# A change to a kernel

A Trainium2 kernel in raw Bass. Each change is traced through the code before it is run; then its result is given, and at the end why.

## The kernel

This version passes the check below.

~~~python
from contextlib import ExitStack
import concourse.bass as bass
from concourse import mybir
F32 = mybir.dt.float32
I32 = mybir.dt.int32
U32 = mybir.dt.uint32
ALU = mybir.AluOpType
ACT = mybir.ActivationFunctionType
P = 128
NF = 27
QUADS = 4
QW = P // QUADS
GRP = 4
GROUPS = [(f, min(GRP, NF - f)) for f in range(0, NF, GRP)]
STEPS = 4
BLOCKS = [(u, min(STEPS * u + STEPS - 1, NF - 1)) for u in range((NF + STEPS - 1) // STEPS)]
BASE = [sum(w for _, w in BLOCKS[:u]) for u in range(len(BLOCKS))]
PAIRS = sum(w for _, w in BLOCKS)
ROWS_PER_BUFFER = 2
def dlrm_tower(nc, dense_ctx, ids, tables, w1, b1, w2, b2, w3, out):
    B, ND = dense_ctx.shape
    TILES = B // P
    H1, H2 = w2.shape
    C1, C2 = H1 // P, H2 // P
    K1 = PAIRS + ND + 1
    NG = len(GROUPS)
    NGV = (NG + 1) // 2
    NGA = NG // 2
    NB = len(BLOCKS)
    JH = QW // 2
    with ExitStack() as ctx:
        def sb(name, shape, dt=F32):
            return ctx.enter_context(nc.sbuf_tensor(name, shape, dt))
        def ps(name, shape):
            return ctx.enter_context(nc.psum_tensor(name, shape, F32))
        def sem(name):
            return ctx.enter_context(nc.semaphore(name))
        idx = sb("idx", [P, TILES, NF], I32)
        ident = sb("ident", [P, P])
        rows = sb("rows", [P, ROWS_PER_BUFFER, NF, P])
        feats = sb("feats", [P, P * NF + QW - NF])
        dots = sb("dots", [P, NB * STEPS, QW])
        turned = sb("turned", [P, QUADS, K1])
        pairs = sb("pairs", [K1, STEPS, P])
        wz = sb("wz", [K1, STEPS, H1])
        w2s = sb("w2s", [P, C1, H2])
        w3s = sb("w3s", [P, C2])
        b2s = sb("b2s", [P, C2])
        h1 = sb("h1", [P, C1, P])
        h2 = sb("h2", [P, C2, P])
        y = sb("y", [1, B])
        turn_ps = ps("turn_ps", [P, 2, GRP, P])
        dots_ps = ps("dots_ps", [P, 2, 512])
        turned_ps = ps("turned_ps", [P, 2, STEPS, P])
        pairs_ps = ps("pairs_ps", [P, 2, STEPS, P])
        h1_ps = turned_ps
        h2_ps = pairs_ps
        y_ps = turned_ps[0:1, 0, 0, :]
        ids_in = sem("ids_in")
        ident_zero = sem("ident_zero")
        ident_done = sem("ident_done")
        blank_zero = sem("blank_zero")
        blank_done = sem("blank_done")
        ones_done = sem("ones_done")
        weights_in = sem("weights_in")
        dense_in = sem("dense_in")
        rows_in = [[sem(f"rows_in_{p}_{g}") for g in range(NG)] for p in range(2)]
        rows_used = [sem(f"rows_used_{p}") for p in range(2)]
        feats_dve = sem("feats_dve")
        feats_act = sem("feats_act")
        dots_done = sem("dots_done")
        dots_dve = sem("dots_dve")
        dots_act = sem("dots_act")
        turned_done = sem("turned_done")
        turned_dve = sem("turned_dve")
        turned_act = sem("turned_act")
        pairs_done = sem("pairs_done")
        pairs_dve = sem("pairs_dve")
        pairs_act = sem("pairs_act")
        h1_done = sem("h1_done")
        h1_dve = sem("h1_dve")
        h1_act = sem("h1_act")
        h2_done = sem("h2_done")
        h2_dve = sem("h2_dve")
        h2_act = sem("h2_act")
        y_done = sem("y_done")
        y_copied = sem("y_copied")
        out_done = sem("out_done")
        feats_bf = feats[:, 0:P * NF].rearrange("p (b f) -> p f b", f=NF)
        n_weight_dmas = (NF - 1) + 2 + 3
        block = ctx.enter_context(nc.Block())
        def lift(eng, copy, done, t, g):
            f, n = GROUPS[g]
            if g < 2 and t > 0:
                eng.wait_ge(dots_done, 2 * t)
            copy(feats_bf[:, f:f + n, :], turn_ps[:, g % 2, 0:n, :]).then_inc(done, 1)
        def move_dots(eng, copy, done, t, h):
            eng.wait_ge(dots_done, 2 * t + h + 1)
            if t > 0:
                eng.wait_ge(turned_done, 2 * t)
            src = dots_ps[:, h, 0:JH * NF].rearrange("p (j m) -> p m j", m=NF)
            copy(dots[:, 0:NF, JH * h:JH * h + JH], src).then_inc(done, 1)
        def move_turned(eng, copy, done, t, h):
            eng.wait_ge(turned_done, 2 * t + h + 1)
            if t > 0:
                eng.wait_ge(pairs_done, t)
            for u, w in BLOCKS[STEPS * h:STEPS * h + STEPS]:
                src = turned_ps[:, h, u % STEPS, :].rearrange("p (q n) -> p q n", q=QUADS)
                last = copy(turned[:, :, BASE[u]:BASE[u] + w], src[:, :, 0:w])
            last.then_inc(done, 1)
        def move_pairs(eng, copy, done, t, h):
            eng.wait_ge(pairs_done, t + 1)
            if t > 0:
                eng.wait_ge(h1_done, 2 * t)
            src = pairs_ps[0:K1, h, 0:2, :].rearrange("k q (v j) -> k v q j", v=STEPS)
            dst = pairs[:, :, 2 * h * QW:(2 * h + 2) * QW].rearrange("k v (q j) -> k v q j", q=2)
            copy(dst, src).then_inc(done, 1)
        @block.sync
        def _(sp):
            sp.dma_start(idx[:], ids.rearrange("(t p) f -> p t f", p=P)).then_inc(ids_in, 16)
            sp.wait_ge(blank_done, 1)
            for m in range(1, NF):
                u, v = m // STEPS, m % STEPS
                first = m * (m - 1) // 2
                sp.dma_start(wz[BASE[u]:BASE[u] + m, v, :], w1[first:first + m, :]).then_inc(weights_in, 16)
            first = NF * (NF - 1) // 2
            sp.dma_start(wz[PAIRS:PAIRS + ND, 0, :], w1[first:first + ND, :]).then_inc(weights_in, 16)
            sp.dma_start(wz[PAIRS + ND:K1, 0, :], b1.rearrange("(a h) -> a h", a=1)).then_inc(weights_in, 16)
            sp.dma_start(w2s[:], w2.rearrange("(c p) h -> p c h", p=P)).then_inc(weights_in, 16)
            with nc.allow_non_contiguous_dma(reason="256 words each, once"):
                sp.dma_start(w3s[:], w3.rearrange("(c p) o -> p (c o)", p=P)).then_inc(weights_in, 16)
                sp.dma_start(b2s[:], b2.rearrange("(c p) -> p c", p=P)).then_inc(weights_in, 16)
            sp.wait_ge(ones_done, 1)
            dense = dense_ctx.rearrange("(t q j) e -> t j q e", q=QUADS, j=QW)
            for t in range(TILES):
                if t > 0:
                    sp.wait_ge(pairs_done, t)
                sp.dma_start(turned[0:QW, :, PAIRS:PAIRS + ND],
                             dense[t]).then_inc(dense_in, 16)
            sp.wait_ge(y_copied, TILES)
            sp.dma_start(out.rearrange("b o -> o b"), y[:]).then_inc(out_done, 16)
            sp.wait_ge(out_done, 16)
        @block.gpsimd
        def _(pool):
            nc.gpsimd.memset(ident[:], 0.0).then_inc(ident_zero, 1)
            pool.wait_ge(ident_zero, 1)
            nc.gpsimd.affine_select(out=ident[:], in_=ident[:], compare_op=ALU.not_equal, fill=1.0, base=0,
                                    pattern=[[-1, P]], channel_multiplier=1).then_inc(ident_done, 1)
            pool.wait_ge(ids_in, 16)
            for t in range(TILES):
                i, p = t // 2, t % 2
                if i > 0:
                    pool.wait_ge(rows_used[p], NG * i)
                for g, (f0, n) in enumerate(GROUPS):
                    for f in range(f0, f0 + n):
                        nc.gpsimd.indirect_dma_start(
                            rows[:, p, f, :], None, tables[f],
                            bass.IndirectOffsetOnAxis(ap=idx[:, t, f:f + 1].bitcast(U32), axis=0),
                        ).then_inc(rows_in[p][g], 16)
        @block.tensor
        def _(pe):
            def turn(t):
                i, p = t // 2, t % 2
                for g, (f, n) in enumerate(GROUPS):
                    pe.wait_ge(rows_in[p][g], (i + 1) * (16 * n))
                    lifted = NGV * t + g // 2 if g % 2 == 0 else NGA * t + g // 2
                    if lifted > 0:
                        pe.wait_ge((feats_dve, feats_act)[g % 2], lifted)
                    for k in range(n):
                        last = nc.tensor.transpose(turn_ps[:, g % 2, k, :], rows[:, p, f + k, :], ident[:])
                    last.then_inc(rows_used[p], 1)
            def gram(t):
                pe.wait_ge(feats_dve, NGV * (t + 1))
                pe.wait_ge(feats_act, NGA * (t + 1))
                for h in range(2):
                    if t > 0:
                        pe.wait_ge((dots_dve, dots_act)[h], t)
                    for j in range(JH * h, JH * h + JH):
                        at = (j - JH * h) * NF
                        for q in range(QUADS):
                            b = (q * QW + j) * NF
                            last = nc.tensor.matmul(dots_ps[q * QW:(q + 1) * QW, h, at:at + NF],
                                                    feats[:, b:b + QW], feats[:, b:b + NF], start=True, stop=True)
                    last.then_inc(dots_done, 1)
            def pair(t):
                pe.wait_ge(dots_dve, t + 1)
                pe.wait_ge(dots_act, t + 1)
                for h in range(2):
                    if h == 0 and t > 0:
                        pe.wait_ge(y_copied, t)
                    for u, _ in BLOCKS[STEPS * h:STEPS * h + STEPS]:
                        src = dots[:, STEPS * u:STEPS * u + STEPS, :].rearrange("p v j -> p (v j)")
                        last = nc.tensor.transpose(turned_ps[:, h, u % STEPS, :], src, ident[:])
                    last.then_inc(turned_done, 1)
                pe.wait_ge(turned_dve, t + 1)
                pe.wait_ge(turned_act, t + 1)
                pe.wait_ge(dense_in, (t + 1) * 16)
                for q in range(QUADS):
                    last = nc.tensor.transpose(pairs_ps[0:K1, q // 2, q % 2, :], turned[:, q, :], ident[:])
                last.then_inc(pairs_done, 1)
            def top(t):
                pe.wait_ge(pairs_dve, t + 1)
                pe.wait_ge(pairs_act, t + 1)
                for c in range(C1):
                    for v in range(STEPS):
                        k = K1 if v == 0 else PAIRS
                        last = nc.tensor.matmul(h1_ps[:, c // (C1 // 2), c % (C1 // 2), :], wz[0:k, v, c * P:(c + 1) * P], pairs[0:k, v, :],
                                                start=(v == 0), stop=(v == STEPS - 1))
                    if (c + 1) % (C1 // 2) == 0:
                        last.then_inc(h1_done, 1)
                pe.wait_ge(h1_dve, t + 1)
                pe.wait_ge(h1_act, t + 1)
                for c in range(C2):
                    for k in range(C1):
                        last = nc.tensor.matmul(h2_ps[:, c, 0, :], w2s[:, k, c * P:(c + 1) * P], h1[:, k, :],
                                                start=(k == 0), stop=(k == C1 - 1))
                    last.then_inc(h2_done, 1)
                pe.wait_ge(h2_dve, t + 1)
                pe.wait_ge(h2_act, t + 1)
                for k in range(C2):
                    last = nc.tensor.matmul(y_ps, w3s[:, k:k + 1], h2[:, k, :], start=(k == 0), stop=(k == C2 - 1))
                last.then_inc(y_done, 1)
            pe.wait_ge(ident_done, 1)
            pe.wait_ge(blank_done, 1)
            pe.wait_ge(ones_done, 1)
            for t in range(TILES):
                turn(t)
                gram(t)
                pair(t)
                if t == 0:
                    pe.wait_ge(weights_in, 16 * n_weight_dmas)
                top(t)
        @block.vector
        def _(dve):
            nc.vector.memset(feats[:, P * NF:], 0.0)
            nc.vector.memset(dots[:, NF:, :], 0.0)
            nc.vector.memset(turned[:, :, PAIRS:], 0.0).then_inc(blank_zero, 1)
            nc.vector.memset(wz[:], 0.0).then_inc(blank_done, 1)
            dve.wait_ge(blank_zero, 1)
            nc.vector.memset(turned[0:QW, :, PAIRS + ND:], 1.0).then_inc(ones_done, 1)
            for i in range(TILES // 2):
                for p in range(2):
                    t = 2 * i + p
                    for g in range(0, NG, 2):
                        dve.wait_ge(rows_used[p], NG * i + g + 1)
                        lift(dve, nc.vector.tensor_copy, feats_dve, t, g)
                    move_dots(dve, nc.vector.tensor_copy, dots_dve, t, 0)
                    move_turned(dve, nc.vector.tensor_copy, turned_dve, t, 0)
                    move_pairs(dve, nc.vector.tensor_copy, pairs_dve, t, 0)
                    dve.wait_ge(h1_done, 2 * t + 1)
                    if t > 0:
                        dve.wait_ge(h2_done, 2 * t)
                    nc.vector.tensor_scalar_max(h1[:, 0:C1 // 2, :], h1_ps[:, 0, 0:C1 // 2, :], 0.0).then_inc(h1_dve, 1)
                    dve.wait_ge(h2_done, 2 * t + 1)
                    if t > 0:
                        dve.wait_ge(y_done, t)
                    nc.vector.tensor_scalar(h2[:, 0, :], h2_ps[:, 0, 0, :], b2s[:, 0:1], 0.0,
                                            ALU.add, ALU.max).then_inc(h2_dve, 1)
                    dve.wait_ge(y_done, t + 1)
                    nc.vector.tensor_copy(y[:, bass.ts(t, P)], y_ps).then_inc(y_copied, 1)
        @block.scalar
        def _(act):
            act.wait_ge(weights_in, 16 * n_weight_dmas)
            for i in range(TILES // 2):
                for p in range(2):
                    t = 2 * i + p
                    for g in range(1, NG, 2):
                        act.wait_ge(rows_used[p], NG * i + g + 1)
                        lift(act, nc.scalar.copy, feats_act, t, g)
                    move_dots(act, nc.scalar.copy, dots_act, t, 1)
                    move_turned(act, nc.scalar.copy, turned_act, t, 1)
                    move_pairs(act, nc.scalar.copy, pairs_act, t, 1)
                    act.wait_ge(h1_done, 2 * t + 2)
                    if t > 0:
                        act.wait_ge(h2_done, 2 * t)
                    nc.scalar.activation(h1[:, C1 // 2:, :], h1_ps[:, 1, 0:C1 // 2, :], ACT.Relu).then_inc(h1_act, 1)
                    act.wait_ge(h2_done, 2 * t + 2)
                    if t > 0:
                        act.wait_ge(y_done, t)
                    nc.scalar.activation(h2[:, 1, :], h2_ps[:, 1, 0, :], ACT.Relu,
                                         bias=b2s[:, 1:2]).then_inc(h2_act, 1)
def kernel(**inputs):
    import numpy as np
    import concourse.bacc as bacc
    from concourse.bass_utils import run_bass_kernel_spmd
    nc = bacc.Bacc("TRN2", target_bir_lowering=False, num_devices=1)
    arrays, dram = {}, {}
    for name, a in inputs.items():
        a = np.ascontiguousarray(a)
        arrays[f"in_{name}_dram"] = a
        dram[name] = nc.dram_tensor(f"in_{name}_dram", a.shape, mybir.dt.from_np(a.dtype), kind="ExternalInput").ap()
    batch = inputs["ids"].shape[0]
    out = nc.dram_tensor("out_0_dram", (batch, 1), F32, kind="ExternalOutput").ap()
    dlrm_tower(nc, dram["dense_ctx"], dram["ids"], [dram[f"tbl_{f}"] for f in range(NF)], dram["W_top1"],
               dram["b_top1"], dram["W_top2"], dram["b_top2"], dram["W_top3"], out)
    r = run_bass_kernel_spmd(nc, [arrays], core_ids=[0])
    return r.results[0]["out_0_dram"]
~~~

## The check

Each version is built for the chip and then run in the instruction-level simulator with its race detector on. The run must end, and the outputs must be finite and agree with the reference within bounds. A version can fail by a data race, a semaphore race, a deadlock, NaN or inf, wrong values, a read of memory that it has not written, or a refusal by the build. The simulator fills memory that was never written with NaN and refuses most reads of bytes that still belong to an earlier tile.

## Change 1, to the kernel above

~~~diff
--- before.py
+++ after.py
@@ -2,32 +2,42 @@
 import concourse.bass as bass
 from concourse import mybir
 F32 = mybir.dt.float32
+F16 = mybir.dt.float16
+BF16 = mybir.dt.bfloat16
 I32 = mybir.dt.int32
 U32 = mybir.dt.uint32
 ALU = mybir.AluOpType
 ACT = mybir.ActivationFunctionType
 P = 128
 NF = 27
+SELECTED = [0, 4, 6, 10, 22, 24, 26]
+GATHERED = [f for f in range(NF) if f not in SELECTED]
+ORDER = GATHERED + SELECTED
+NS = len(SELECTED)
+NGA = len(GATHERED)
+RP = 125
+RP_EVEN = 112
 QUADS = 4
 QW = P // QUADS
 GRP = 4
-GROUPS = [(f, min(GRP, NF - f)) for f in range(0, NF, GRP)]
+GROUPS = [(f, min(GRP, NGA - f)) for f in range(0, NGA, GRP)]
+NG = len(GROUPS)
+EARLY = 2 * NG
 STEPS = 4
 BLOCKS = [(u, min(STEPS * u + STEPS - 1, NF - 1)) for u in range((NF + STEPS - 1) // STEPS)]
-BASE = [sum(w for _, w in BLOCKS[:u]) for u in range(len(BLOCKS))]
+NB = len(BLOCKS)
+BASE = [sum(w for _, w in BLOCKS[:u]) for u in range(NB)]
 PAIRS = sum(w for _, w in BLOCKS)
-ROWS_PER_BUFFER = 2
-def dlrm_tower(nc, dense_ctx, ids, tables, w1, b1, w2, b2, w3, out):
+JH = QW // 2
+PARTS = 3
+def dlrm_tower(nc, dense_ctx, ids, tables, w1_steps, w2, b2, w3, out):
     B, ND = dense_ctx.shape
     TILES = B // P
     H1, H2 = w2.shape
     C1, C2 = H1 // P, H2 // P
     K1 = PAIRS + ND + 1
-    NG = len(GROUPS)
-    NGV = (NG + 1) // 2
-    NGA = NG // 2
-    NB = len(BLOCKS)
-    JH = QW // 2
+    CH = [tables[f].shape[0] // RP for f in SELECTED]
+    CMAX = max(CH)
     with ExitStack() as ctx:
         def sb(name, shape, dt=F32):
             return ctx.enter_context(nc.sbuf_tensor(name, shape, dt))
@@ -37,12 +47,19 @@
             return ctx.enter_context(nc.semaphore(name))
         idx = sb("idx", [P, TILES, NF], I32)
         ident = sb("ident", [P, P])
-        rows = sb("rows", [P, ROWS_PER_BUFFER, NF, P])
-        feats = sb("feats", [P, P * NF + QW - NF])
+        ident16 = sb("ident16", [P, P], F16)
+        row_no_int = {c: sb(f"row_no_int_{c}", [P, c], I32) for c in sorted(set(CH))}
+        row_no = {c: sb(f"row_no_{c}", [P, c]) for c in row_no_int}
+        wide_ids = sb("wide_ids", [P, 2, TILES, P], F16)
+        stage = sb("stage", [P, 3, CMAX * P])
+        part = sb("part", [P, 2, PARTS, CMAX * P], BF16)
+        hot = sb("hot", [P, 2, CMAX, B], BF16)
+        rows = sb("rows", [P, TILES, NGA, P])
+        feats = sb("feats", [P, B * NF + QW - NF])
         dots = sb("dots", [P, NB * STEPS, QW])
         turned = sb("turned", [P, QUADS, K1])
         pairs = sb("pairs", [K1, STEPS, P])
-        wz = sb("wz", [K1, STEPS, H1])
+        w1s = sb("w1s", [K1, STEPS, H1])
         w2s = sb("w2s", [P, C1, H2])
         w3s = sb("w3s", [P, C2])
         b2s = sb("b2s", [P, C2])
@@ -56,16 +73,30 @@
         h1_ps = turned_ps
         h2_ps = pairs_ps
         y_ps = turned_ps[0:1, 0, 0, :]
+        wide_ps = [turned_ps[:, k].rearrange("p a b -> p (a b)").bitcast(F16)[:, 0:B] for k in range(2)]
+        select_ps = [pairs_ps[:, k].rearrange("p a b -> p (a b)") for k in range(2)]
         ids_in = sem("ids_in")
         ident_zero = sem("ident_zero")
         ident_done = sem("ident_done")
-        blank_zero = sem("blank_zero")
+        ident16_done = sem("ident16_done")
+        row_no_int_done = sem("row_no_int_done")
+        row_no_done = sem("row_no_done")
         blank_done = sem("blank_done")
         ones_done = sem("ones_done")
+        table_in = [sem(f"table_in_{k}") for k in range(3)]
         weights_in = sem("weights_in")
         dense_in = sem("dense_in")
-        rows_in = [[sem(f"rows_in_{p}_{g}") for g in range(NG)] for p in range(2)]
-        rows_used = [sem(f"rows_used_{p}") for p in range(2)]
+        rows_in = [[sem(f"rows_in_{t}_{g}") for g in range(NG)] for t in range(TILES)]
+        wide_done = sem("wide_done")
+        spread_done = sem("spread_done")
+        hot_done = sem("hot_done")
+        high_done = sem("high_done")
+        rest_done = sem("rest_done")
+        mid_done = sem("mid_done")
+        low_done = sem("low_done")
+        select_done = sem("select_done")
+        feats_sel = sem("feats_sel")
+        turn_done = sem("turn_done")
         feats_dve = sem("feats_dve")
         feats_act = sem("feats_act")
         dots_done = sem("dots_done")
@@ -86,14 +117,17 @@
         y_done = sem("y_done")
         y_copied = sem("y_copied")
         out_done = sem("out_done")
-        feats_bf = feats[:, 0:P * NF].rearrange("p (b f) -> p f b", f=NF)
-        n_weight_dmas = (NF - 1) + 2 + 3
-        block = ctx.enter_context(nc.Block())
-        def lift(eng, copy, done, t, g):
-            f, n = GROUPS[g]
-            if g < 2 and t > 0:
-                eng.wait_ge(dots_done, 2 * t)
-            copy(feats_bf[:, f:f + n, :], turn_ps[:, g % 2, 0:n, :]).then_inc(done, 1)
+        feats_fb = feats[:, 0:B * NF].rearrange("p (b f) -> p f b", f=NF)
+        N_WEIGHTS = 4
+        def lifter(n):
+            if n < EARLY:
+                return feats_act, n + 1
+            late = n - EARLY
+            return (feats_dve, late // 2 + 1) if late % 2 == 0 else (feats_act, EARLY + late // 2 + 1)
+        def lift(eng, copy, n):
+            t, (f, m) = n // NG, GROUPS[n % NG]
+            eng.wait_ge(turn_done, n + 1)
+            copy(feats_fb[:, f:f + m, t * P:(t + 1) * P], turn_ps[:, n % 2, 0:m, :]).then_inc(lifter(n)[0], 1)
         def move_dots(eng, copy, done, t, h):
             eng.wait_ge(dots_done, 2 * t + h + 1)
             if t > 0:
@@ -103,29 +137,30 @@
         def move_turned(eng, copy, done, t, h):
             eng.wait_ge(turned_done, 2 * t + h + 1)
             if t > 0:
-                eng.wait_ge(pairs_done, t)
+                eng.wait_ge(pairs_done, 2 * t)
             for u, w in BLOCKS[STEPS * h:STEPS * h + STEPS]:
                 src = turned_ps[:, h, u % STEPS, :].rearrange("p (q n) -> p q n", q=QUADS)
                 last = copy(turned[:, :, BASE[u]:BASE[u] + w], src[:, :, 0:w])
             last.then_inc(done, 1)
         def move_pairs(eng, copy, done, t, h):
-            eng.wait_ge(pairs_done, t + 1)
+            eng.wait_ge(pairs_done, 2 * t + h + 1)
             if t > 0:
                 eng.wait_ge(h1_done, 2 * t)
             src = pairs_ps[0:K1, h, 0:2, :].rearrange("k q (v j) -> k v q j", v=STEPS)
             dst = pairs[:, :, 2 * h * QW:(2 * h + 2) * QW].rearrange("k v (q j) -> k v q j", q=2)
             copy(dst, src).then_inc(done, 1)
+        block = ctx.enter_context(nc.Block())
         @block.sync
         def _(sp):
             sp.dma_start(idx[:], ids.rearrange("(t p) f -> p t f", p=P)).then_inc(ids_in, 16)
-            sp.wait_ge(blank_done, 1)
-            for m in range(1, NF):
-                u, v = m // STEPS, m % STEPS
-                first = m * (m - 1) // 2
-                sp.dma_start(wz[BASE[u]:BASE[u] + m, v, :], w1[first:first + m, :]).then_inc(weights_in, 16)
-            first = NF * (NF - 1) // 2
-            sp.dma_start(wz[PAIRS:PAIRS + ND, 0, :], w1[first:first + ND, :]).then_inc(weights_in, 16)
-            sp.dma_start(wz[PAIRS + ND:K1, 0, :], b1.rearrange("(a h) -> a h", a=1)).then_inc(weights_in, 16)
+            for k, f in enumerate(SELECTED):
+                if k >= 3:
+                    sp.wait_ge(low_done, k - 2)
+                table = tables[f].rearrange("(p c) d -> p (c d)", p=RP)
+                n = CH[k] * P
+                for p0, p1 in ((0, RP_EVEN), (RP_EVEN, RP)):
+                    sp.dma_start(stage[p0:p1, k % 3, 0:n], table[p0:p1, :]).then_inc(table_in[k % 3], 16)
+            sp.dma_start(w1s[:], w1_steps).then_inc(weights_in, 16)
             sp.dma_start(w2s[:], w2.rearrange("(c p) h -> p c h", p=P)).then_inc(weights_in, 16)
             with nc.allow_non_contiguous_dma(reason="256 words each, once"):
                 sp.dma_start(w3s[:], w3.rearrange("(c p) o -> p (c o)", p=P)).then_inc(weights_in, 16)
@@ -134,9 +169,8 @@
             dense = dense_ctx.rearrange("(t q j) e -> t j q e", q=QUADS, j=QW)
             for t in range(TILES):
                 if t > 0:
-                    sp.wait_ge(pairs_done, t)
-                sp.dma_start(turned[0:QW, :, PAIRS:PAIRS + ND],
-                             dense[t]).then_inc(dense_in, 16)
+                    sp.wait_ge(pairs_done, 2 * t)
+                sp.dma_start(turned[0:QW, :, PAIRS:PAIRS + ND], dense[t]).then_inc(dense_in, 16)
             sp.wait_ge(y_copied, TILES)
             sp.dma_start(out.rearrange("b o -> o b"), y[:]).then_inc(out_done, 16)
             sp.wait_ge(out_done, 16)
@@ -146,68 +180,97 @@
             pool.wait_ge(ident_zero, 1)
             nc.gpsimd.affine_select(out=ident[:], in_=ident[:], compare_op=ALU.not_equal, fill=1.0, base=0,
                                     pattern=[[-1, P]], channel_multiplier=1).then_inc(ident_done, 1)
+            for c in row_no:
+                nc.gpsimd.iota(row_no_int[c][:], pattern=[[1, c]], base=0,
+                               channel_multiplier=c).then_inc(row_no_int_done, 1)
             pool.wait_ge(ids_in, 16)
             for t in range(TILES):
-                i, p = t // 2, t % 2
-                if i > 0:
-                    pool.wait_ge(rows_used[p], NG * i)
                 for g, (f0, n) in enumerate(GROUPS):
-                    for f in range(f0, f0 + n):
+                    for i in range(f0, f0 + n):
+                        f = GATHERED[i]
                         nc.gpsimd.indirect_dma_start(
-                            rows[:, p, f, :], None, tables[f],
+                            rows[:, t, i, :], None, tables[f],
                             bass.IndirectOffsetOnAxis(ap=idx[:, t, f:f + 1].bitcast(U32), axis=0),
-                        ).then_inc(rows_in[p][g], 16)
+                        ).then_inc(rows_in[t][g], 16)
         @block.tensor
         def _(pe):
-            def turn(t):
-                i, p = t // 2, t % 2
-                for g, (f, n) in enumerate(GROUPS):
-                    pe.wait_ge(rows_in[p][g], (i + 1) * (16 * n))
-                    lifted = NGV * t + g // 2 if g % 2 == 0 else NGA * t + g // 2
-                    if lifted > 0:
-                        pe.wait_ge((feats_dve, feats_act)[g % 2], lifted)
-                    for k in range(n):
-                        last = nc.tensor.transpose(turn_ps[:, g % 2, k, :], rows[:, p, f + k, :], ident[:])
-                    last.then_inc(rows_used[p], 1)
-            def gram(t):
-                pe.wait_ge(feats_dve, NGV * (t + 1))
-                pe.wait_ge(feats_act, NGA * (t + 1))
-                for h in range(2):
-                    if t > 0:
-                        pe.wait_ge((dots_dve, dots_act)[h], t)
-                    for j in range(JH * h, JH * h + JH):
-                        at = (j - JH * h) * NF
-                        for q in range(QUADS):
-                            b = (q * QW + j) * NF
-                            last = nc.tensor.matmul(dots_ps[q * QW:(q + 1) * QW, h, at:at + NF],
-                                                    feats[:, b:b + QW], feats[:, b:b + NF], start=True, stop=True)
-                    last.then_inc(dots_done, 1)
-            def pair(t):
+            def spread(k):
+                pe.wait_ge(wide_done, k + 1)
+                if k >= 2:
+                    pe.wait_ge(hot_done, 2 * (k - 1))
+                for t in range(TILES):
+                    last = nc.tensor.transpose(wide_ps[k % 2][0:RP, t * P:(t + 1) * P], wide_ids[:, k % 2, t, 0:RP],
+                                               ident16[:])
+                last.then_inc(spread_done, 1)
+            def select(k):
+                if k >= 2:
+                    pe.wait_ge(feats_sel, k - 1)
+                for s in range(PARTS):
+                    pe.wait_ge((high_done, mid_done, low_done)[s], k + 1)
+                    for c in range(CH[k]):
+                        if s == 0 and c == 0:
+                            pe.wait_ge(hot_done, 2 * k + 1)
+                        if s == 0 and c == CH[k] // 2:
+                            pe.wait_ge(hot_done, 2 * k + 2)
+                        last = nc.tensor.matmul(select_ps[k % 2], part[0:RP, k % 2, s, c * P:(c + 1) * P],
+                                                hot[0:RP, k % 2, c, :], start=(s == 0 and c == 0),
+                                                stop=(s == PARTS - 1 and c == CH[k] - 1))
+                last.then_inc(select_done, 1)
+            def turn(n):
+                t, (f, m) = n // NG, GROUPS[n % NG]
+                pe.wait_ge(rows_in[t][n % NG], 16 * m)
+                if n >= 2:
+                    pe.wait_ge(*lifter(n - 2))
+                for i in range(m):
+                    last = nc.tensor.transpose(turn_ps[:, n % 2, i, :], rows[:, t, f + i, :], ident[:])
+                last.then_inc(turn_done, 1)
+            def gram(t, h):
+                pe.wait_ge(feats_sel, NS)
+                pe.wait_ge(*lifter(NG * t + NG - 2))
+                pe.wait_ge(*lifter(NG * t + NG - 1))
+                if t > 0:
+                    pe.wait_ge((dots_dve, dots_act)[h], t)
+                for j in range(JH * h, JH * h + JH):
+                    at = (j - JH * h) * NF
+                    for q in range(QUADS):
+                        b = (t * P + q * QW + j) * NF
+                        last = nc.tensor.matmul(dots_ps[q * QW:(q + 1) * QW, h, at:at + NF],
+                                                feats[:, b:b + QW], feats[:, b:b + NF], start=True, stop=True)
+                last.then_inc(dots_done, 1)
+            def turn_dots(t):
                 pe.wait_ge(dots_dve, t + 1)
                 pe.wait_ge(dots_act, t + 1)
                 for h in range(2):
-                    if h == 0 and t > 0:
-                        pe.wait_ge(y_copied, t)
+                    if t > 0:
+                        pe.wait_ge((h1_dve, h1_act)[h], t)
                     for u, _ in BLOCKS[STEPS * h:STEPS * h + STEPS]:
                         src = dots[:, STEPS * u:STEPS * u + STEPS, :].rearrange("p v j -> p (v j)")
                         last = nc.tensor.transpose(turned_ps[:, h, u % STEPS, :], src, ident[:])
                     last.then_inc(turned_done, 1)
+            def turn_pairs(t):
                 pe.wait_ge(turned_dve, t + 1)
                 pe.wait_ge(turned_act, t + 1)
                 pe.wait_ge(dense_in, (t + 1) * 16)
-                for q in range(QUADS):
-                    last = nc.tensor.transpose(pairs_ps[0:K1, q // 2, q % 2, :], turned[:, q, :], ident[:])
-                last.then_inc(pairs_done, 1)
-            def top(t):
+                for h in range(2):
+                    if t > 0:
+                        pe.wait_ge((h2_dve, h2_act)[h], t)
+                    for q in (2 * h, 2 * h + 1):
+                        last = nc.tensor.transpose(pairs_ps[0:K1, h, q % 2, :], turned[:, q, :], ident[:])
+                    last.then_inc(pairs_done, 1)
+            def layer1(t):
                 pe.wait_ge(pairs_dve, t + 1)
                 pe.wait_ge(pairs_act, t + 1)
+                if t > 0:
+                    pe.wait_ge(y_copied, t)
                 for c in range(C1):
                     for v in range(STEPS):
                         k = K1 if v == 0 else PAIRS
-                        last = nc.tensor.matmul(h1_ps[:, c // (C1 // 2), c % (C1 // 2), :], wz[0:k, v, c * P:(c + 1) * P], pairs[0:k, v, :],
+                        last = nc.tensor.matmul(h1_ps[:, c // (C1 // 2), c % (C1 // 2), :],
+                                                w1s[0:k, v, c * P:(c + 1) * P], pairs[0:k, v, :],
                                                 start=(v == 0), stop=(v == STEPS - 1))
                     if (c + 1) % (C1 // 2) == 0:
                         last.then_inc(h1_done, 1)
+            def layer2(t):
                 pe.wait_ge(h1_dve, t + 1)
                 pe.wait_ge(h1_act, t + 1)
                 for c in range(C2):
@@ -215,83 +278,241 @@
                         last = nc.tensor.matmul(h2_ps[:, c, 0, :], w2s[:, k, c * P:(c + 1) * P], h1[:, k, :],
                                                 start=(k == 0), stop=(k == C1 - 1))
                     last.then_inc(h2_done, 1)
+            def layer3(t):
                 pe.wait_ge(h2_dve, t + 1)
                 pe.wait_ge(h2_act, t + 1)
                 for k in range(C2):
                     last = nc.tensor.matmul(y_ps, w3s[:, k:k + 1], h2[:, k, :], start=(k == 0), stop=(k == C2 - 1))
                 last.then_inc(y_done, 1)
+            pe.wait_ge(ident16_done, 1)
+            spread(0)
             pe.wait_ge(ident_done, 1)
+            for k in range(NS):
+                if k + 1 < NS:
+                    spread(k + 1)
+                select(k)
+                for n in range(EARLY * k // NS, EARLY * (k + 1) // NS):
+                    turn(n)
             pe.wait_ge(blank_done, 1)
             pe.wait_ge(ones_done, 1)
-            for t in range(TILES):
-                turn(t)
-                gram(t)
-                pair(t)
-                if t == 0:
-                    pe.wait_ge(weights_in, 16 * n_weight_dmas)
-                top(t)
+            pe.wait_ge(weights_in, 16 * N_WEIGHTS)
+            gram(0, 0)
+            gram(0, 1)
+            turn_dots(0)
+            gram(1, 0)
+            turn_pairs(0)
+            gram(1, 1)
+            layer1(0)
+            turn_dots(1)
+            layer2(0)
+            turn_pairs(1)
+            layer3(0)
+            layer1(1)
+            for n in range(2 * NG, 3 * NG - 1):
+                turn(n)
+            layer2(1)
+            turn(3 * NG - 1)
+            layer3(1)
+            gram(2, 0)
+            gram(2, 1)
+            turn_dots(2)
+            turn(3 * NG)
+            turn_pairs(2)
+            turn(3 * NG + 1)
+            layer1(2)
+            turn(3 * NG + 2)
+            layer2(2)
+            turn(3 * NG + 3)
+            layer3(2)
+            turn(4 * NG - 1)
+            gram(3, 0)
+            gram(3, 1)
+            turn_dots(3)
+            turn_pairs(3)
+            layer1(3)
+            layer2(3)
+            layer3(3)
         @block.vector
         def _(dve):
-            nc.vector.memset(feats[:, P * NF:], 0.0)
+            copy = nc.vector.tensor_copy
+            def rest(k):
+                dve.wait_ge(high_done, k + 1)
+                n = CH[k] * P
+                nc.vector.tensor_tensor(stage[0:RP, k % 3, 0:n], stage[0:RP, k % 3, 0:n], part[0:RP, k % 2, 0, 0:n],
+                                        ALU.subtract).then_inc(rest_done, 1)
+            def low(k):
+                dve.wait_ge(mid_done, k + 1)
+                n = CH[k] * P
+                nc.vector.tensor_tensor(part[0:RP, k % 2, 2, 0:n], stage[0:RP, k % 3, 0:n], part[0:RP, k % 2, 1, 0:n],
+                                        ALU.subtract).then_inc(low_done, 1)
+            def one_hot(k, h):
+                if h == 0:
+                    dve.wait_ge(spread_done, k + 1)
+                    if k >= 2:
+                        dve.wait_ge(select_done, k - 1)
+                half = CH[k] // 2
+                for c in range(h * half, h * half + half):
+                    last = nc.vector.tensor_scalar(hot[0:RP, k % 2, c, :], wide_ps[k % 2][0:RP, :],
+                                                   row_no[CH[k]][0:RP, c:c + 1], None, ALU.is_equal)
+                last.then_inc(hot_done, 1)
+            def relu1(t):
+                dve.wait_ge(h1_done, 2 * t + 1)
+                nc.vector.tensor_scalar_max(h1[:, 0:C1 // 2, :], h1_ps[:, 0, 0:C1 // 2, :], 0.0).then_inc(h1_dve, 1)
+            def relu2(t):
+                dve.wait_ge(h2_done, 2 * t + 1)
+                nc.vector.tensor_scalar(h2[:, 0, :], h2_ps[:, 0, 0, :], b2s[:, 0:1], 0.0,
+                                        ALU.add, ALU.max).then_inc(h2_dve, 1)
+            def copy_y(t):
+                dve.wait_ge(y_done, t + 1)
+                copy(y[:, t * P:(t + 1) * P], y_ps).then_inc(y_copied, 1)
+            nc.vector.memset(feats[:, B * NF:], 0.0)
             nc.vector.memset(dots[:, NF:, :], 0.0)
-            nc.vector.memset(turned[:, :, PAIRS:], 0.0).then_inc(blank_zero, 1)
-            nc.vector.memset(wz[:], 0.0).then_inc(blank_done, 1)
-            dve.wait_ge(blank_zero, 1)
+            nc.vector.memset(turned[:, :, PAIRS:], 0.0).then_inc(blank_done, 1)
+            dve.wait_ge(ident_done, 1)
+            copy(ident16[:], ident[:]).then_inc(ident16_done, 1)
+            dve.wait_ge(blank_done, 1)
             nc.vector.memset(turned[0:QW, :, PAIRS + ND:], 1.0).then_inc(ones_done, 1)
-            for i in range(TILES // 2):
-                for p in range(2):
-                    t = 2 * i + p
-                    for g in range(0, NG, 2):
-                        dve.wait_ge(rows_used[p], NG * i + g + 1)
-                        lift(dve, nc.vector.tensor_copy, feats_dve, t, g)
-                    move_dots(dve, nc.vector.tensor_copy, dots_dve, t, 0)
-                    move_turned(dve, nc.vector.tensor_copy, turned_dve, t, 0)
-                    move_pairs(dve, nc.vector.tensor_copy, pairs_dve, t, 0)
-                    dve.wait_ge(h1_done, 2 * t + 1)
-                    if t > 0:
-                        dve.wait_ge(h2_done, 2 * t)
-                    nc.vector.tensor_scalar_max(h1[:, 0:C1 // 2, :], h1_ps[:, 0, 0:C1 // 2, :], 0.0).then_inc(h1_dve, 1)
-                    dve.wait_ge(h2_done, 2 * t + 1)
-                    if t > 0:
-                        dve.wait_ge(y_done, t)
-                    nc.vector.tensor_scalar(h2[:, 0, :], h2_ps[:, 0, 0, :], b2s[:, 0:1], 0.0,
-                                            ALU.add, ALU.max).then_inc(h2_dve, 1)
-                    dve.wait_ge(y_done, t + 1)
-                    nc.vector.tensor_copy(y[:, bass.ts(t, P)], y_ps).then_inc(y_copied, 1)
+            dve.wait_ge(row_no_int_done, len(row_no))
+            for c in row_no:
+                copy(row_no[c][:], row_no_int[c][:]).then_inc(row_no_done, 1)
+            dve.wait_ge(row_no_done, len(row_no))
+            for k in range(NS):
+                if k == 0:
+                    one_hot(0, 0)
+                    rest(0)
+                else:
+                    rest(k)
+                    one_hot(k, 0)
+                low(k)
+                one_hot(k, 1)
+            move_dots(dve, copy, dots_dve, 0, 0)
+            move_turned(dve, copy, turned_dve, 0, 0)
+            move_dots(dve, copy, dots_dve, 1, 0)
+            move_pairs(dve, copy, pairs_dve, 0, 0)
+            relu1(0)
+            move_turned(dve, copy, turned_dve, 1, 0)
+            relu2(0)
+            move_pairs(dve, copy, pairs_dve, 1, 0)
+            copy_y(0)
+            relu1(1)
+            for n in range(2 * NG, 3 * NG - 1, 2):
+                lift(dve, copy, n)
+            relu2(1)
+            lift(dve, copy, 3 * NG - 1)
+            copy_y(1)
+            move_dots(dve, copy, dots_dve, 2, 0)
+            move_turned(dve, copy, turned_dve, 2, 0)
+            move_pairs(dve, copy, pairs_dve, 2, 0)
+            lift(dve, copy, 3 * NG + 1)
+            relu1(2)
+            relu2(2)
+            lift(dve, copy, 3 * NG + 3)
+            copy_y(2)
+            move_dots(dve, copy, dots_dve, 3, 0)
+            move_turned(dve, copy, turned_dve, 3, 0)
+            move_pairs(dve, copy, pairs_dve, 3, 0)
+            relu1(3)
+            relu2(3)
+            copy_y(3)
         @block.scalar
         def _(act):
-            act.wait_ge(weights_in, 16 * n_weight_dmas)
-            for i in range(TILES // 2):
-                for p in range(2):
-                    t = 2 * i + p
-                    for g in range(1, NG, 2):
-                        act.wait_ge(rows_used[p], NG * i + g + 1)
-                        lift(act, nc.scalar.copy, feats_act, t, g)
-                    move_dots(act, nc.scalar.copy, dots_act, t, 1)
-                    move_turned(act, nc.scalar.copy, turned_act, t, 1)
-                    move_pairs(act, nc.scalar.copy, pairs_act, t, 1)
-                    act.wait_ge(h1_done, 2 * t + 2)
-                    if t > 0:
-                        act.wait_ge(h2_done, 2 * t)
-                    nc.scalar.activation(h1[:, C1 // 2:, :], h1_ps[:, 1, 0:C1 // 2, :], ACT.Relu).then_inc(h1_act, 1)
-                    act.wait_ge(h2_done, 2 * t + 2)
-                    if t > 0:
-                        act.wait_ge(y_done, t)
-                    nc.scalar.activation(h2[:, 1, :], h2_ps[:, 1, 0, :], ACT.Relu,
-                                         bias=b2s[:, 1:2]).then_inc(h2_act, 1)
+            copy = nc.scalar.copy
+            def widen(k):
+                if k >= 2:
+                    act.wait_ge(spread_done, k - 1)
+                f = SELECTED[k]
+                copy(wide_ids[:, k % 2, :, :], idx[:, :, f:f + 1].to_broadcast([P, TILES, P])).then_inc(wide_done, 1)
+            def high(k):
+                act.wait_ge(table_in[k % 3], 32 * (k // 3 + 1))
+                if k >= 2:
+                    act.wait_ge(select_done, k - 1)
+                n = CH[k] * P
+                copy(part[0:RP, k % 2, 0, 0:n], stage[0:RP, k % 3, 0:n]).then_inc(high_done, 1)
+            def mid(k):
+                act.wait_ge(rest_done, k + 1)
+                n = CH[k] * P
+                copy(part[0:RP, k % 2, 1, 0:n], stage[0:RP, k % 3, 0:n]).then_inc(mid_done, 1)
+            def lift_selected(k):
+                act.wait_ge(select_done, k + 1)
+                copy(feats_fb[:, NGA + k, :], select_ps[k % 2]).then_inc(feats_sel, 1)
+            def relu1(t):
+                act.wait_ge(h1_done, 2 * t + 2)
+                nc.scalar.activation(h1[:, C1 // 2:, :], h1_ps[:, 1, 0:C1 // 2, :], ACT.Relu).then_inc(h1_act, 1)
+            def relu2(t):
+                act.wait_ge(h2_done, 2 * t + 2)
+                nc.scalar.activation(h2[:, 1, :], h2_ps[:, 1, 0, :], ACT.Relu, bias=b2s[:, 1:2]).then_inc(h2_act, 1)
+            act.wait_ge(ids_in, 16)
+            widen(0)
+            for k in range(NS):
+                if k + 1 < NS:
+                    widen(k + 1)
+                high(k)
+                mid(k)
+                if k > 0:
+                    lift_selected(k - 1)
+                    for n in range(EARLY * (k - 1) // NS, EARLY * k // NS):
+                        lift(act, copy, n)
+            lift_selected(NS - 1)
+            for n in range(EARLY * (NS - 1) // NS, EARLY):
+                lift(act, copy, n)
+            move_dots(act, copy, dots_act, 0, 1)
+            move_turned(act, copy, turned_act, 0, 1)
+            move_pairs(act, copy, pairs_act, 0, 1)
+            move_dots(act, copy, dots_act, 1, 1)
+            act.wait_ge(weights_in, 16 * N_WEIGHTS)
+            relu1(0)
+            move_turned(act, copy, turned_act, 1, 1)
+            relu2(0)
+            move_pairs(act, copy, pairs_act, 1, 1)
+            relu1(1)
+            for n in range(2 * NG + 1, 3 * NG - 1, 2):
+                lift(act, copy, n)
+            relu2(1)
+            move_dots(act, copy, dots_act, 2, 1)
+            move_turned(act, copy, turned_act, 2, 1)
+            lift(act, copy, 3 * NG)
+            move_pairs(act, copy, pairs_act, 2, 1)
+            relu1(2)
+            lift(act, copy, 3 * NG + 2)
+            relu2(2)
+            lift(act, copy, 4 * NG - 1)
+            move_dots(act, copy, dots_act, 3, 1)
+            move_turned(act, copy, turned_act, 3, 1)
+            move_pairs(act, copy, pairs_act, 3, 1)
+            relu1(3)
+            relu2(3)
+def first_layer_rows(nd):
+    at = []
+    for v in range(STEPS):
+        for u, w in BLOCKS:
+            m = STEPS * u + v
+            for n in range(min(m, w) if m < NF else 0):
+                lo, hi = sorted((ORDER[n], ORDER[m]))
+                at.append((BASE[u] + n, v, hi * (hi - 1) // 2 + lo))
+    return at + [(PAIRS + e, 0, NF * (NF - 1) // 2 + e) for e in range(nd)]
 def kernel(**inputs):
     import numpy as np
     import concourse.bacc as bacc
     from concourse.bass_utils import run_bass_kernel_spmd
     nc = bacc.Bacc("TRN2", target_bir_lowering=False, num_devices=1)
     arrays, dram = {}, {}
-    for name, a in inputs.items():
+    def give(name, a):
         a = np.ascontiguousarray(a)
         arrays[f"in_{name}_dram"] = a
         dram[name] = nc.dram_tensor(f"in_{name}_dram", a.shape, mybir.dt.from_np(a.dtype), kind="ExternalInput").ap()
+    for name, a in inputs.items():
+        if name not in ("W_top1", "b_top1"):
+            give(name, a)
+    w1 = np.asarray(inputs["W_top1"])
+    nd = inputs["dense_ctx"].shape[1]
+    steps = np.zeros((PAIRS + nd + 1, STEPS, w1.shape[1]), w1.dtype)
+    part, step, row = np.array(first_layer_rows(nd)).T
+    steps[part, step] = w1[row]
+    steps[-1, 0] = inputs["b_top1"]
+    give("w1_steps", steps)
     batch = inputs["ids"].shape[0]
     out = nc.dram_tensor("out_0_dram", (batch, 1), F32, kind="ExternalOutput").ap()
-    dlrm_tower(nc, dram["dense_ctx"], dram["ids"], [dram[f"tbl_{f}"] for f in range(NF)], dram["W_top1"],
-               dram["b_top1"], dram["W_top2"], dram["b_top2"], dram["W_top3"], out)
+    dlrm_tower(nc, dram["dense_ctx"], dram["ids"], [dram[f"tbl_{f}"] for f in range(NF)], dram["w1_steps"],
+               dram["W_top2"], dram["b_top2"], dram["W_top3"], out)
     r = run_bass_kernel_spmd(nc, [arrays], core_ids=[0])
     return r.results[0]["out_0_dram"]
~~~

### Trace

1. The hunks, in order.
- Constants: `SELECTED` (7 tables), `GATHERED` (20), `GROUPS` of 4, so `NG` = 5 and `EARLY` = 10. `PAIRS` stays 3+7+11+15+19+23+26 = 104.
- SBUF: `ident16`, `row_no*`, `wide_ids`, `stage`, `part` and `hot` are new. `rows` holds all tiles, `feats` grows to `B * NF + QW - NF`, and `w1s` replaces `wz`.
- PSUM: `wide_ps` aliases the two `turned_ps` banks and `select_ps` the two `pairs_ps` banks.
- Semaphores: `table_in[3]`, `rows_in[t][g]`, `spread_done`, `hot_done`, `high/rest/mid/low_done`, `select_done`, `feats_sel` and `turn_done` are added. `pairs_done` now counts two per tile.
- `lift`, `move_turned` and `move_pairs` get new counts. SP loads tables and one packed first layer.
- Pool adds iotas and gathers only the unselected fields.
- PE, DVE and ACT get hand-ordered schedules. The DVE memset of the feats tail moves from `P * NF:` to `B * NF:`.
- The host packs `w1_steps`.

`select_ps` of 512 columns against `hot[..., B]` makes B = 512 and `TILES` = 4, which agrees with the hand schedule's tiles 0 to 3.

2. Does the stage ring lose data? Load k=3 waits `low_done` 1, which is low(0), the last reader of slot 0. k=6 waits 4, which is low(3). high(3) waits `table_in[0]` for 64, two DMAs of 16 per round. A second round is issued only after low(0), itself behind high(0)'s full 32. The two partial loads cover partitions 0:112 and 112:125, and every reader uses `0:RP`. No gap in the ring.

3. Is the table split exact and legal? `high` rounds fp32 to bf16, `rest` subtracts it, `mid` rounds the rest, and `low` stores the remainder: three 8-bit pieces of a 24-bit significand. The one-hot is bf16 and sums land in fp32. Row number is `p*c + i`, matching `"(p c) d -> p (c d)"`. fp16 ids are exact up to 2048; table sizes are not printed, nor whether each `CH` is even, so neither that nor the SBUF total can be formed. The fp16 transposes write unit-step even runs of 128 two-byte elements. The Trainium skill's PSUM page states that in this form each element lands at its own address.

4. The select pipeline, run by hand.
- spread(2) needs `hot_done` 2 (both halves of k=0). one_hot(2,0) needs `select_done` 1. select(2) needs `feats_sel` 1, from ACT's k=1 trip.
- Early turns per k are 0 | 1 | 2,3 | 4 | 5,6 | 7 | 8,9.
- turn(6) in k=4 needs lift(4), done in ACT's k=4 trip after mid(4). mid(4) needs rest(4), which does not depend on turn(6).
- turn(9) in k=6 needs `feats_act` 8, and ACT's k=6 trip does lift(7).

The counts are met, with no circular wait.

5. Late lifts. DVE takes 10, 12, 14, 16, 18 (`feats_dve` up to 5) and ACT takes 11, 13, 15, 17, 19 (`feats_act` up to 15). `lifter(19)` gives 10+4+1 = 15. turn(17) needs lift(15), which ACT does after move_turned(2). turn(18) needs lift(16), done after move_pairs(2), and turn_pairs(2) is already issued. This schedule moves forward.

6. Aliased PSUM banks. turn_dots(0) overwrites `wide_ps`; select(6) waited for `hot_done` 14, so every read is over. turn_pairs(0) overwrites `select_ps` after gram waited `feats_sel` 7. layer3(0) writes `y_ps` after turn_pairs(1) waited `turned_dve` 2. layer1(1) waits `y_copied` 1. Does turn_dots(2) race with copy_y(1), having no `y_copied` wait? It waits `dots_dve` 3, incremented by a DVE instruction behind copy_y(1), and the skill calls the VectorE queue strict FIFO. Bank 0 is protected that way.

7. SBUF reuse in the top. move_dots(1,·) waits `turned_done` 2, move_turned(1,·) waits `pairs_done` 2, and move_pairs(1,·) waits `h1_done` 2. relu1(1) waits on layer1(1), behind layer2(0) on PE, and the skill says matmuls complete in program order. DVE reads `b2s` only after `h2_done`, behind PE's `weights_in` wait. These are ordered.

8. Who writes every column that gram reads? The stationary operand is `feats[:, b:b + QW]`, 32 columns from `b = (t * P + q * QW + j) * NF`, while a sample holds 27. The last 5 columns are features 0 to 4 of the next sample. In the old kernel each tile reused one 128-sample buffer, and the sample after the last was the memset tail `P * NF:`. Now the tail memset covers only `B * NF:`, columns 13824 to 13828.
- Tile 0, q=3, j=31: b = 127*27 = 3429, reading up to 3460. Columns 3456 to 3460 are tile 1, sample 0, features 0 to 4, written by lift(5) and lift(6). turn(7) and turn(8) waited for those before gram(0,·). Written and ordered.
- Tile 1, q=3, j=31, in gram(1,1): b = 255*27 = 6885, reading 6885 to 6916. Columns 6912 to 6916 are tile 2, sample 0, features 0 to 4. Their writers are lift(10) and lift(11), which wait `turn_done` 11 and 12. PE issues turn(10) only after `layer1(1)`, well behind `gram(1, 1)`.

Could anything else fill them? lift_selected writes `feats_fb[:, NGA + k, :]`, feature places 20 to 26 of all samples, never 0 to 4. No other memset touches `feats`. So these five columns are unwritten on every schedule.

9. Does gram's wait list close it? It has `feats_sel`, `lifter(NG*t + NG-2)`, `lifter(NG*t + NG-1)` and the dots wait. For t=1 those are `feats_act` 9 and 10, lifts 8 and 9, all of tile 1. Nothing reaches tile 2. The same gap recurs for gram(2,1): b = 383*27 = 10341, whose last five columns start at 10368 and belong to lift(15) and lift(16), turned after turn_dots(2). gram(3,1) ends in the zero tail and is covered.

10. Is the garbage harmless? Stationary columns 27 to 31 make output partitions 123 to 127 of `dots_ps`, and `move_dots` copies all 128 partitions into `dots`. turn_dots then feeds them to the array, and only `src[:, :, 0:w]` with w at most 26 discards those columns. If the transpose passes values through, the final outputs would not use them. Yet the matmul itself has already read never-written bytes, filled with NaN, and the check names such a read as a failure. The later write by lift(10) is ordered behind gram through `turn_done`, so this is not a race.

11. Host packing: `lo, hi` sorted through `ORDER` gives each unordered pair once, the bias goes to row -1, and padding is zero. Its values are consistent.

12. Weighing. Semaphores, banks and ring reuse hold as traced. The certain fault is the five-column overhang of gram(1,1) into tile 2's unlifted features. The forecast is a read of unwritten memory, with NaN on the way as the alternative name for the same event; a pass remains only if discarded NaN rows are tolerated.

Verdict before the run: it reads memory that it has not written, or goes out of bounds (chance of passing: 15 in 100).

### Result

The version read memory that it had not written, or went out of bounds.

~~~text
RuntimeError: Attempt to read data for sbuf tensor feats (id: 16) accessed memory that's partially uninitialized
~~~

## Trying a fix

Step 8 found this fault: `feats` in the message is the stationary operand of `gram(1, 1)`, partially uninitialized at columns 6912 to 6916. `gram(2, 1)` repeats it at 10368. Both overhangs need initialized bytes before PE's `blank_done` wait, leaving the schedule of late turns intact.

~~~diff
--- before.py
+++ after.py
@@ -366,5 +366,6 @@
                 dve.wait_ge(y_done, t + 1)
                 copy(y[:, t * P:(t + 1) * P], y_ps).then_inc(y_copied, 1)
-            nc.vector.memset(feats[:, B * NF:], 0.0)
+            for t in range(2, TILES + 1):
+                nc.vector.memset(feats[:, t * P * NF:t * P * NF + QW - NF], 0.0)
             nc.vector.memset(dots[:, NF:, :], 0.0)
             nc.vector.memset(turned[:, :, PAIRS:], 0.0).then_inc(blank_done, 1)
~~~

Three five-column memsets start at 6912, 10368 and 13824, ahead of the `blank_done` increment. Tile 1 is left out because its early lifts could race with a memset. The lifts of tiles 2 and 3 follow PE's `blank_done` wait through `turn_done`, and `lift_selected` touches only features 20 to 26. No space is added. The remaining risk is a later fault or race that this stop hid, although the traced counts hold. Chance of passing: 84 in 100.

The patched version passed the check.

The run bears out the cause: with three memsets of `QW - NF` columns the check passes. It was not run on a chip. The patch cures the read and adds no wait. The forecast's "its early lifts could race with a memset" is false: PE waits for `ident16_done`, which DVE increments after the memsets, before any turn.

## Why change 1 failed

The rule is the check's: no matmul operand may cover memory never written, even where the result is dropped later. The kernel before the change kept it by reusing one 128-sample buffer for every tile, so that each last sample ran into the tail zeroed at `P * NF:`. The long buffer has such a tail only behind its last tile.

On a chip (not run) the five columns would hold leftover bytes. They reach only output partitions 123 to 127. `turn_dots` sends those through the array, and `src[:, :, 0:w]` drops them. Whether a leftover NaN or inf could spread in that transpose is not established here, so harm is unclear.

The trace in hindsight. Step 8 decided it, by following the five extra columns across the edge of tile 1. Step 9 has one false line, "Nothing reaches tile 2": `feats_sel` at 7 covers feature places 20 to 26 of every tile, tile 2 included. The missing places are 0 to 4, so the finding stands.

The second gap that step 9 named, in `gram(2, 1)`, is closed in the patched version too. The result settles step 10's doubt: discarding the columns later does not excuse the read. Step 3 left the table sizes, the evenness of `CH` and the space sum open because they are not printed. The patched version keeps those lines and met no refusal.

To carry over. When a per-tile buffer with a zeroed tail becomes one long buffer and an operand is wider than one record, compute the last record's read at each tile edge, and check that the neighbour's bytes are written before it.
